# A change to a kernel

A Trainium2 kernel in raw Bass. Each change is traced through the code before it is run; then its result is given, and at the end why.

## The inputs

The reference program's inputs, by name, type and shape:

~~~text
L0_attn_x: float32 [8, 512, 256]
L0_attn_ln_w: float32 [256]
L0_attn_ln_b: float32 [256]
L0_attn_Wq: float32 [256, 256]
L0_attn_Wk: float32 [256, 256]
L0_attn_Wv: float32 [256, 512]
L0_attn_Wg: float32 [256, 512]
L0_attn_g_norm_w: float32 [128]
L0_attn_Wo: float32 [512, 256]
L0_ffn_wqkv: float32 [2, 256, 1536]
L0_ffn_q_scale: float32 [2, 64]
L0_ffn_k_scale: float32 [2, 64]
L0_ffn_wo: float32 [2, 512, 256]
L0_ffn_ln_g: float32 [2, 256]
L0_ffn_ln_b: float32 [2, 256]
L0_ffn_w1: float32 [2, 256, 1364]
L0_ffn_b1: float32 [2, 1364]
L0_ffn_w2: float32 [2, 682, 256]
L0_ffn_b2: float32 [2, 256]
L1_attn_W_DQ: float32 [256, 64]
L1_attn_W_UQ: float32 [64, 256]
L1_attn_W_QR: float32 [64, 128]
L1_attn_W_DKV: float32 [256, 64]
L1_attn_W_UK: float32 [64, 256]
L1_attn_W_UV: float32 [64, 256]
L1_attn_W_KR: float32 [256, 8]
L1_attn_W_O: float32 [256, 256]
L1_ffn_gate_w: float32 [256, 8]
L1_ffn_w1: float32 [8, 256, 1024]
L1_ffn_w2: float32 [8, 1024, 256]
~~~

## The kernel

This version passes the check below. Parts that the changes do not touch are left out, as marked.

~~~python
import concourse.bass as bass
from concourse import mybir
from contextlib import ExitStack
import numpy as np
F32 = mybir.dt.float32
BF16 = mybir.dt.bfloat16
I32 = mybir.dt.int32
ALU = mybir.AluOpType
ACT = mybir.ActivationFunctionType
AX = mybir.AxisListType
P = 128
B, T, D = 8, 512, 256
NT = T // P
DC = D // P
# ... lines 15 to 17 left out
DEPTH, HEADS, DH, WINDOW = 2, 8, 64, 128
INNER = HEADS * DH
HID = 682
HCH = 120
NHC = 6
HSZ = [min(HCH, HID - HCH * c) for c in range(NHC)]
# ... lines 24 to 26 left out
SQ24 = float(np.sqrt(np.float32(LDH + LDR)))
E, F = 8, 1024
# ... lines 29 to 37 stand in the diff
        for t in range(NT):
            j += ([("xT", t + 1)] if t + 1 < NT else []) + [("v", t)]
# ... lines 40 to 91 left out
    at, cols, firsts, before = 0, [], [], []
# ... lines 93 to 102 left out
def build(nc, I, O):
    x_d = I["x"].rearrange("b (t p) c -> b p t c", p=P)
    out_d = O.rearrange("b (t p) c -> (b t) p c", p=P)
    scratch = lambda n, s, dt=F32: nc.dram_tensor(n, s, dt, kind="Internal").ap()
    S = {
        "cur": scratch("cur_s", [B, P, NT, D]),
# ... lines 109 to 124 stand in the diff
    colsA, beforeA = ring(act_jobs(l))
    colsD, beforeD = ring(dve_jobs(l))
    ctx = ExitStack()
    with ctx:
        def sb(name, shape, dt=F32):
            return ctx.enter_context(nc.sbuf_tensor(f"L{l}_{name}", shape, dt))
        def sem(name):
            return ctx.enter_context(nc.semaphore(f"L{l}_{name}"))
# ... lines 133 to 142 left out
        for n, shape in (second if l else first) + both + layer:
# ... lines 144 to 146 left out
        St = sb("St", [P, NT, 2, DH])
        ident = sb("ident", [P, P])
        identb = sb("identb", [P, P], BF16)
        tri = sb("tri", [P, P])
# ... lines 151 to 157 stand in the diff
        z = sb("z", [P, NT, D])
        zT = sb("zT", [P, DC, T])
# ... lines 160 to 192 left out
        hT = qkT.rearrange("p c n -> p (c n)")[:, 0:NHC * T].rearrange("p (c n) -> p c n", c=NHC)
# ... lines 194 to 207 left out
        if l:
            Vaug = sb("Vaug", [P, NT, LH, 32])
            iota8 = sb("iota8", [P, NT, E])
# ... lines 211 to 217 stand in the diff
            rows_i = sb("rows_i", [P, 2 * NT], I32)
            zero_in = sem("zero_in")
        attn = z
        attnT = zT
        s2 = s_tm
# ... lines 223 to 234 left out
        loaded = sem("loaded")
# ... lines 236 to 239 left out
        def bsem(name):
            s = sem(name)
            per_batch.append(s)
            return s
        x_in = bsem("x_in")
# ... lines 245 to 249 left out
        v_step = bsem("v_step")
# ... lines 251 to 262 left out
        stores = bsem("stores")
        arrive = bsem("arrive")
        p_const = sem("p_const")
        go = {e: sem("go_" + e) for e in ("pe", "act", "dve", "pool")}
        if l == 0:
            var_first = sem("var_first")
            rstd_first = sem("rstd_first")
# ... lines 270 to 274 left out
        else:
# ... lines 276 to 278 left out
            kpad = bsem("kpad")
            lexp = bsem("lexp")
# ... lines 281 to 286 stand in the diff
        others = [n for n in W if n not in names]
        @block.sync
        def _(sp):
            for n in names:
                sp.dma_start(W[n][:], source[n]).then_inc(loaded, 16)
            if l:
                sp.dma_start(cin[:], S["cur"][0]).then_inc(loaded, 16)
            else:
                sp.dma_start(x_tm[:], x_d[0]).then_inc(loaded, 16)
            for n in others:
                sp.dma_start(W[n][:], source[n]).then_inc(loaded_rest, 16)
# ... lines 298 to 303 stand in the diff
                    sp.dma_start(s_tm[:], S["s"][b]).then_inc(x_in, 16)
                else:
                    sp.wait_ge(norm, NT)
                    sp.dma_start(x_tm[:], x_d[following]).then_inc(next_in, 16)
                for t in range(NT):
                    sp.wait_ge(outD, DJ["wo", t] + 1)
                    sp.dma_start(hB[1:P, t, :], cur[0:P - 1, t, P:D]).then_inc(shifted[t], 16)
                    if t == 0:
                        sp.dma_start(hB[0:1, 0, :], I["zrow"]).then_inc(shifted[t], 16)
                    else:
                        sp.dma_start(hB[0:1, t, :], cur[P - 1:P, t - 1, P:D]).then_inc(shifted[t], 16)
                if l == 0:
                    sp.wait_ge(outD, DJ["w2", NT - 1] + 1)
                    sp.dma_start(S["cur"][b], cur[:]).then_inc(stores, 16)
                    sp.wait_ge(outD, DJ["rout", NT - 1] + 1)
                    sp.dma_start(S["s"][b], s_tm[:]).then_inc(stores, 16)
                    sp.wait_ge(stores, 32)
                else:
# ... lines 322 to 332 stand in the diff
                sp.wait_ge(arrive, 4)
                for s in per_batch:
                    sp.sem_clear(s)
                for g in go.values():
                    sp.sem_inc(g, 1)
            with sp.Fori(0, B - 1) as b:
                batch(b, b + 1)
            batch(B - 1, B - 1)
            if l:
                sp.dma_start(S["count"], counts[:, 0, :]).then_inc(zero_in, 16)
# ... lines 343 to 349 stand in the diff
            def slotA(name):
                k = AJ[name]
                assert k == na[0], (name, k, na[0])
# ... lines 353 to 376 left out
            def latent_attention():
# ... lines 378 to 406 left out
                def values(g):
                    pe.wait_ge(masked, 4 * g + 4)
                    pe.wait_ge(outA, AJ["lv", NT - 1] + 1)
                    ps = slotA(("av", g))
                    for kt, off in enumerate(KEYS):
                        for i in range(4):
                            last = nc.tensor.matmul(ps[32 * i:32 * i + 32, kt * P:T], Vaug[:, kt, 4 * g + i, :],
                                                    Pl[:, g % 2, i, off:off + T - kt * P], start=(kt == 0), stop=(kt == NT - 1))
                    last.then_inc(mmA, 1)
# ... lines 416 to 584 left out
                    project(ps[:, 0:D], lambda c: hT[0:rows[c], c, tile_cols(t)], lambda c: W["w2"][0:rows[c], c, :], NHC).then_inc(mmD, 1)
# ... lines 586 to 613 left out
            def latent_attention():
                for t in range(NT):
                    act.wait_ge(outD, DJ["w2", t] + 1)
                    nc.scalar.activation(z[:, t, :], cur[:, t, :], ACT.Silu).then_inc(fin_silu, 1)
                for t in range(NT):
                    by_channel(("x1T", t), t)
                for t in range(NT):
                    ps = take(("lv", t))
                    nc.scalar.copy(Vaug[:, t, :, 0:LDH], ps[:, 0:D].rearrange("p (h d) -> p h d", h=LH)).then_inc(outA, 1)
                def av(g):
                    ps = take(("av", g))
                    nc.scalar.copy(aT[:, g, :], ps[:, 0:T]).then_inc(outA, 1)
                def pad_keys(g, i):
                    r = slice(32 * i, 32 * i + 32)
                    nc.scalar.copy(Kpad[r, g % 2, i, :], KT[r, g, :]).then_inc(kpad, 1)
                act.wait_ge(outD, DJ["kc", 0] + 1)
                for i in range(4):
                    pad_keys(0, i)
                act.wait_ge(outD, DJ["rt",] + 1)
                nc.scalar.activation(rt[:, 1], rt[:, 0], ACT.Exp).then_inc(a_step, 1)
                for g in range(LG):
                    for i in range(4):
                        act.wait_ge(outD, DJ["sc", 4 * g + i] + 1)
                        ph = Pl[:, g % 2, i, :]
                        nc.scalar.activation(ph, ph, ACT.Exp, scale=1.0 / SQ24).then_inc(lexp, 1)
                        if g < LG - 1:
                            pad_keys(g + 1, i)
                    if g > 0:
                        av(g - 1)
                av(LG - 1)
                for t in range(NT):
                    ps = take(("attnT", t))
                    nc.scalar.copy(attnT[:, :, t * P:(t + 1) * P], ps[:, 0:D].rearrange("p (c n) -> p c n", c=DC)).then_inc(outA, 1)
# ... lines 647 to 722 left out
        def _(pool):
            n = [0]
            def step(ins):
                n[0] += 1
                ins.then_inc(p_const, 1)
                pool.wait_ge(p_const, n[0])
            step(nc.gpsimd.memset(ident[:], 0.0))
            step(nc.gpsimd.affine_select(out=ident[:], in_=ident[:], compare_op=ALU.not_equal, fill=1.0, base=0,
                                         pattern=[[-1, P]], channel_multiplier=1))
            step(nc.gpsimd.tensor_copy(identb[:], ident[:]))
            step(nc.gpsimd.memset(tri[:], 1.0))
            step(nc.gpsimd.affine_select(out=tri[:], in_=tri[:], compare_op=ALU.is_ge, fill=0.0, base=0,
                                         pattern=[[1, P]], channel_multiplier=-1))
            step(nc.gpsimd.memset(maskw[:], 0.0))
            step(nc.gpsimd.affine_select(out=maskw[:, 0, :], in_=maskw[:, 0, :], compare_op=ALU.is_ge, fill=-1e30, base=0,
                                         pattern=[[1, P]], channel_multiplier=-1))
            step(nc.gpsimd.affine_select(out=maskw[:, 1, :], in_=maskw[:, 1, :], compare_op=ALU.is_ge, fill=-1e30, base=0,
                                         pattern=[[-1, P]], channel_multiplier=1))
            step(nc.gpsimd.memset(half[:], -0.5))
            if l:
                for e in range(E):
                    step(nc.gpsimd.memset(iota8[:, :, e:e + 1], float(E - e)))
                    step(nc.gpsimd.memset(region[:, :, e:e + 1], float(e * REG)))
# ... lines 746 to 751 stand in the diff
                step(nc.gpsimd.memset(Vaug[:], 0.0))
                step(nc.gpsimd.memset(Vaug[:, :, :, LDH:LDH + 1], 1.0))
# ... lines 754 to 762 left out
            with pool.Fori(0, B) as b:
# ... lines 764 to 779 left out
                if l:
                    norm_scale(0)
                    norm_scale(1)
                    for g in range(LG):
                        pool.wait_ge(outD, DJ["lq", g] + 1)
                        nc.gpsimd.tensor_tensor(QT[:, g, :], rm1[:, g % 2, :], rm2[:, g % 2, :], ALU.add).then_inc(lq_rdy, 1)
                    for h in range(LH):
                        pool.wait_ge(lexp, h + 1)
                        ph = Pl[:, (h // 4) % 2, h % 4, :]
                        nc.gpsimd.tensor_tensor(ph[:, 0:P], ph[:, 0:P], tri[:], ALU.mult)
                        nc.gpsimd.tensor_tensor(ph[:, 512:640], ph[:, 512:640], tri[:], ALU.mult)
                        pair = ph[:, 896:1152].rearrange("p (a n) -> p a n", a=2)
                        nc.gpsimd.tensor_tensor(pair, pair, tri[:].unsqueeze(1).broadcast_to((P, 2, P)), ALU.mult).then_inc(masked, 1)
# ... lines 793 to 803 stand in the diff
                pool.wait_ge(go["pool"], 1)
                pool.sem_clear(go["pool"])
        @block.vector
        def _(dve):
# ... lines 808 to 814 left out
            def step(ins):
                ns[0] += 1
                ins.then_inc(v_step, 1)
                dve.wait_ge(v_step, ns[0])
# ... lines 819 to 845 left out
            def router_pick(k):
# ... lines 847 to 854 left out
                else:
                    nc.vector.tensor_tensor(rt[:, 3], rt[:, 5], rt[:, 6], ALU.add).then_inc(chosen, 1)
# ... lines 857 to 860 left out
            def router_ranks():
                ps = take(("rank",))
                rank = ps[:, 0:NT * E].rearrange("p (t e) -> p t e", t=NT)
                total = ps[:, NT * E:2 * NT * E].rearrange("p (t e) -> p t e", t=NT)
                for t in range(NT):
                    step(nc.vector.tensor_tensor(counts[:, t + 1], total[:, t], counts[:, t], ALU.add))
                nc.vector.tensor_tensor(rt[:, 1], rank, counts[:, 0:NT], ALU.add).then_inc(outD, 1)
                dve.wait_ge(outD, DJ["rank",] + 1)
            def router_rows():
                step(nc.vector.tensor_tensor(rt[:, 2], rt[:, 1], region[:], ALU.add))
                for k in range(TOPK):
# ... lines 872 to 877 stand in the diff
                if t == 0:
                    dve.wait_ge(x_in, 32)
                dve.wait_ge(fin_silu, t + 1)
                step(nc.vector.tensor_tensor(z[:, t, :], z[:, t, :], s_tm[:, t, :], ALU.mult))
# ... lines 882 to 888 stand in the diff
                for t in range(NT):
                    ln_apply(t, [x_tm[:, t, :]], xn)
# ... lines 891 to 894 left out
                nc.vector.tensor_tensor(rm2[:, 0, :], ps[:, T:2 * T], W["lsin"][:], ALU.mult).then_inc(outD, 1)
# ... lines 896 to 898 left out
                for g in range(LG):
                    ps = take(("kc", g))
                    nc.vector.tensor_tensor(KT[:, g, :], ps[:, 0:T], KrT, ALU.add).then_inc(outD, 1)
# ... lines 902 to 907 left out
                for h in range(LH):
# ... lines 909 to 913 left out
                    ph = Pl[:, g % 2]
                    ps = take(("sa", h))
                    nc.vector.tensor_scalar(ph[:, i, 0:512], ps, 80.0, -80.0, ALU.min, ALU.max).then_inc(outD, 1)
                    ps = take(("sb", h))
                    nc.vector.tensor_scalar(ph[:, i, 512:1024], ps, 80.0, -80.0, ALU.min, ALU.max).then_inc(outD, 1)
                    ps = take(("sc", h))
                    nc.vector.tensor_scalar(ph[:, i, 1024:1280], ps[:, 0:256], 80.0, -80.0, ALU.min, ALU.max).then_inc(outD, 1)
# ... lines 921 to 929 left out
                        router_rows()
# ... lines 931 to 936 stand in the diff
                    nc.vector.tensor_copy(s2[:, t, :], ps[:, 0:D]).then_inc(outD, 1)
            def by_token(g):
                ps = take(("aTM", g))
                pv = ps.rearrange("p (t h d) -> p t h d", t=NT, h=4)
                rg = rd[:, :, 4 * g:4 * g + 4]
                step(nc.vector.reciprocal(rg, pv[:, :, :, LDH]))
                nc.vector.tensor_tensor(attn[:, :, 4 * g * LDH:4 * (g + 1) * LDH].rearrange("p t (h d) -> p t h d", h=4), pv[:, :, :, 0:LDH],
                                        rg.unsqueeze(3).broadcast_to((P, NT, 4, LDH)), ALU.mult).then_inc(outD, 1)
# ... lines 945 to 954 left out
            if l == 0:
                for t in range(NT):
                    nc.vector.bn_stats(stat[:, t, 0, :], x_tm[:, t, :]).then_inc(var_first, 1)
                    dve.wait_ge(var_first, 2 * t + 1)
                    nc.vector.bn_aggr(mv[:, t, :], stat[:, t, 0:1, :]).then_inc(var_first, 1)
# ... lines 960 to 966 stand in the diff
                    dve.wait_ge(rinv_rdy, t + 1)
                    nc.vector.tensor_tensor(heads(qk[:, t, :], 16), heads(qk[:, t, :], 16), per_head(rinv[:, t, :], DH), ALU.mult).then_inc(qk_rdy, 1)
                for t in range(NT):
                    ps = take(("qk", t))
                    pv = ps[:].rearrange("p (a h d) -> p a h d", a=2, h=8)
                    o1 = qk[:, t, :].rearrange("p (a h d) -> p a h d", a=2, h=8)
                    o2 = rot[:, t % 2, :].rearrange("p (a h d) -> p a h d", a=2, h=8)
                    if t >= 2:
                        dve.wait_ge(rinv_rdy, t - 1)
# ... lines 976 to 983 stand in the diff
                    if t:
# ... lines 985 to 996 left out
                if l == 0:
                    for t in range(NT):
                        ps = take(("rqk", t))
                        pv = ps[:, 0:512].rearrange("p (h a d) -> p h a d", h=8, a=2)
                        o1 = rqk[:, t, :].rearrange("p (h a d) -> p h a d", h=8, a=2)
                        o2 = rot[:, t % 2, 0:512].rearrange("p (h a d) -> p h a d", h=8, a=2)
# ... lines 1003 to 1013 left out
                        nc.vector.tensor_reduce(mx[:, u, :], heads(pA[:, colsA[AJ["S", u]]], 4)[:, :, lo:256], AX.X, ALU.max, negate=True).then_inc(mx_rdy, 1)
# ... lines 1015 to 1100 left out
                for t in range(NT):
                    ps = take(("w2", t))
                    nc.vector.tensor_tensor(cur[:, t, :], ps[:, 0:D], cur[:, t, :], ALU.add).then_inc(outD, 1)
# ... lines 1104 to 1110 left out
                if l == 0:
                    for t in range(NT):
# ... lines 1113 to 1135 stand in the diff
        k128 = sb("k128", [P, B * T // P])
        full = sb("full", [P, E, B * T // P])
        tl = sb("tl", [P, E])
        end = sb("end", [P, E + 1])
        jot = sb("jot", [P, NTILES])
        past = sb("past", [P, NTILES, E])
        tmp = sb("tmp", [P, NTILES, E])
        ex = sb("ex", [P, NTILES])
        start = sb("start", [P, NTILES])
# ... lines 1145 to 1183 stand in the diff
            def step(ins):
# ... lines 1185 to 1295 stand in the diff
            def step(ins):
                n[0] += 1
                ins.then_inc(v_step, 1)
                dve.wait_ge(v_step, n[0])
            by_expert = lambda ap: ap.unsqueeze(1).broadcast_to((P, NTILES, E))
            dve.wait_ge(const, 1)
            dve.wait_ge(cl, 16)
            step(nc.vector.tensor_tensor(full[:], cnt[:].unsqueeze(2).broadcast_to((P, E, NK)), k128[:].unsqueeze(1).broadcast_to((P, E, NK)), ALU.is_gt))
            step(nc.vector.tensor_reduce(tl[:], full[:], AX.X, ALU.add))
            step(nc.vector.memset(end[:, 0:1], 0.0))
            for e in range(E):
                step(nc.vector.tensor_tensor(end[:, e + 1:e + 2], end[:, e:e + 1], tl[:, e:e + 1], ALU.add))
            step(nc.vector.tensor_tensor(past[:], jot[:].unsqueeze(2).broadcast_to((P, NTILES, E)), by_expert(end[:, 1:E + 1]), ALU.is_ge))
            step(nc.vector.tensor_reduce(ex[:], past[:], AX.X, ALU.add))
            step(nc.vector.tensor_tensor(tmp[:], past[:], by_expert(tl[:]), ALU.mult))
            step(nc.vector.tensor_reduce(start[:], tmp[:], AX.X, ALU.add))
            step(nc.vector.tensor_tensor(start[:], jot[:], start[:], ALU.subtract))
# ... lines 1313 to 1426 stand in the diff
    ang = (np.arange(T, dtype=f)[:, None] * inv.astype(f)).astype(np.float64)
    gamma = 1.0 - 2.0 ** (-5.0 - np.arange(RH))
# ... lines 1429 to 1439 left out
    base = (hi.astype(np.float64) + 0.4 * DH) / (1.4 * DH)
# ... lines 1441 to 1460 left out
def arrange(a):
    ch = lambda w: np.ascontiguousarray(w.reshape((-1, P) + w.shape[1:]).swapaxes(0, 1))
# ... lines 1463 to 1475 left out
    w2 = np.zeros((HCH, DEPTH, NHC, D), np.float32)
# ... lines 1477 to 1501 left out
    r["w_lWq"] = wq.reshape(LAT, 2, LG, P)
    r["w_lWk"] = wk.reshape(LAT, LG, P)
    r["w_lWkr"] = wkr.reshape(DC, P, 2, P).transpose(1, 2, 0, 3)
# ... lines 1505 to 1512 stand in the diff
    import concourse.bacc as _bacc
    from concourse import mybir as _mybir
# ... lines 1515 to 1518 left out
    ins = {k: nc.dram_tensor(f"in_{k}", v.shape, _mybir.dt.from_np(v.dtype), kind="ExternalInput").ap() for k, v in arrays.items()}
# ... lines 1520 to 1523 left out
~~~

## The check

Each version is built for the chip and then run in the instruction-level simulator with its race detector on. The run must end, and the outputs must be finite and agree with the reference within bounds. A version can fail by a data race, a semaphore race, a deadlock, NaN or inf, wrong values, a read of memory that it has not written, or a refusal by the build. The simulator fills memory that was never written with NaN and refuses most reads of bytes that still belong to an earlier tile.

## Change 1, to the kernel above

~~~diff
--- before.py
+++ after.py
@@ -29,9 +29,10 @@
 FC = F // P
 TOPK = 2
 REG = B * T + P
-NTILES = (B * T * TOPK + E * (P - 1)) // P + 1
-UNROLL = 18
-assert NTILES % UNROLL == 0
+NTILES = (B * T * TOPK + E * (P - 1)) // P
+RW = D + 2
+NW = 3
+NX = 4
 def act_jobs(l):
     if l == 0:
         j = [("xT", 0)]
@@ -109,16 +110,13 @@
         "s": scratch("s_s", [B, P, NT, D]),
         "x1": scratch("x1_s", [B, P, NT, D]),
         "s2": scratch("s2_s", [B, P, NT, D]),
-        "route": scratch("route_s", [B, P, 4, NT]),
         "count": scratch("count_s", [P, E]),
-        "rows": scratch("rows_s", [E * REG + P, D]),
-        "tile": scratch("tile_s", [P, 3, E]),
-        "y": scratch("y_s", [NTILES * P, D]),
+        "rows": scratch("rows_s", [E * REG + P, RW]),
+        "acc": scratch("acc_s", [B * T + P, D]),
     }
     block_layer(nc, I, 0, x_d, S)
     block_layer(nc, I, 1, x_d, S)
-    block_moe(nc, I, S)
-    block_out(nc, S, out_d)
+    block_moe(nc, I, S, out_d)
 def block_layer(nc, I, l, x_d, S):
     AJ = {n: i for i, n in enumerate(act_jobs(l))}
     DJ = {n: i for i, n in enumerate(dve_jobs(l))}
@@ -151,7 +149,7 @@
         maskw = sb("maskw", [P, 2, P], BF16)
         half = sb("half", [P, 16])
         x_tm = sb("x_tm", [P, NT, D])
-        xn = sb("xn", [P, NT, D])
+        xn = sb("xn", [P, NT, RW if l else D])
         cur = sb("cur", [P, NT, D])
         curT = sb("curT", [P, DC, T + 1])
         hB = sb("hB", [P, NT, P])
@@ -211,7 +209,8 @@
             region = sb("region", [P, NT, E])
             before = sb("before", [P, P])
             ones = sb("ones", [P, P])
-            zrows = sb("zrows", [P, D])
+            zrows = sb("zrows", [P, RW])
+            token = sb("token", [P, NT])
             counts = sb("counts", [P, NT + 1, E])
             counts_i = sb("counts_i", [P, E], I32)
             route = sb("route", [P, 4, NT])
@@ -281,6 +280,8 @@
             masked = bsem("masked")
             chosen = bsem("chosen")
             rows_rdy = bsem("rows_rdy")
+            weight_rdy = bsem("weight_rdy")
+            first_out = sem("first_out")
             scattered = sem("scattered")
         block = ctx.enter_context(nc.Block())
         names = [n for n in W if n in ("wqkv", "fC", "fS", "qks", "rWo", "rgn")]
@@ -298,6 +299,8 @@
             sp.wait_ge(const_v, 1)
             if l:
                 sp.dma_start(S["rows"][E * REG:E * REG + P, :], zrows[:]).then_inc(zero_in, 16)
+                sp.dma_start(S["acc"][0:B * T, :].rearrange("(p n) c -> p n c", p=P), zrows[:, 0:D].unsqueeze(1).broadcast_to((P, B * T // P, D))).then_inc(zero_in, 16)
+                sp.dma_start(S["acc"][B * T:B * T + P, :], zrows[:, 0:D]).then_inc(zero_in, 16)
             def batch(b, following):
                 if l:
                     sp.dma_start(x_tm[:], x_d[b]).then_inc(x_in, 16)
@@ -322,11 +325,9 @@
                     sp.dma_start(cin[:], S["cur"][following]).then_inc(next_in, 16)
                     sp.wait_ge(x1_rdy, NT)
                     sp.dma_start(S["x1"][b], x_tm[:]).then_inc(stores, 16)
-                    sp.wait_ge(rows_rdy, 1)
-                    sp.dma_start(S["route"][b], route[:]).then_inc(stores, 16)
                     sp.wait_ge(outD, DJ["lo", NT - 1] + 1)
                     sp.dma_start(S["s2"][b], s2[:]).then_inc(stores, 16)
-                    sp.wait_ge(stores, 16 * 3)
+                    sp.wait_ge(stores, 16 * 2)
                 sp.wait_ge(next_in, 16)
                 if l:
                     sp.wait_ge(x_in, 32)
@@ -343,7 +344,7 @@
                 for e in range(E):
                     end = sp.value_load(counts_i[0:1, e:e + 1], min_val=0, max_val=B * T)
                     sp.dma_start(S["rows"][bass.ds(end + e * REG, P), :], zrows[:]).then_inc(zero_in, 16)
-                sp.wait_ge(zero_in, 16 * (E + 2))
+                sp.wait_ge(zero_in, 16 * (E + 4))
         @block.tensor
         def _(pe):
             na, nd = [0], [0]
@@ -746,6 +747,8 @@
                 step(nc.gpsimd.memset(Kpad, 0.0))
                 step(nc.gpsimd.memset(ones[:], 1.0))
                 step(nc.gpsimd.memset(zrows[:], 0.0))
+                step(nc.gpsimd.iota(zrows[:, D + 1:D + 2].bitcast(I32), [[0, 1]], base=B * T, channel_multiplier=1))
+                step(nc.gpsimd.iota(token[:], [[P, NT]], base=0, channel_multiplier=1, allow_small_or_imprecise_dtypes=True))
                 step(nc.gpsimd.memset(counts[:], 0.0))
                 step(nc.gpsimd.affine_select(out=before[:], in_=ones[:], compare_op=ALU.is_ge, fill=0.0, base=-1,
                                              pattern=[[1, P]], channel_multiplier=-1))
@@ -793,11 +796,13 @@
                         if h % 4 == 3 and h // 4 >= 2:
                             pool.wait_ge(rows_rdy, 1)
                             k = h // 4 - 2
+                            pool.wait_ge(weight_rdy, k + 1)
                             for t in range(NT):
                                 nc.gpsimd.indirect_dma_start(out=S["rows"], out_offset=bass.IndirectOffsetOnAxis(ap=rows_i[:, k * NT + t:k * NT + t + 1], axis=0),
-                                                             in_=xn[:, t, :], in_offset=None).then_inc(scattered, 16)
+                                                             in_=xn[:, t, :], in_offset=None).then_inc(scattered if k else first_out, 16)
                     pool.wait_ge(masked, LH)
-                    pool.wait_ge(scattered, b * (16 * TOPK * NT) + 16 * TOPK * NT)
+                    pool.wait_ge(first_out, b * (16 * NT) + 16 * NT)
+                    pool.wait_ge(scattered, b * (16 * NT) + 16 * NT)
                 else:
                     pool.wait_ge(rstd, 3)
                 pool.sem_inc(arrive, 1)
@@ -872,6 +877,9 @@
                     step(nc.vector.tensor_tensor(rt[:, 4], rt[:, 2], rt[:, 5 + k], ALU.mult))
                     step(nc.vector.tensor_reduce(route[:, k, :], rt[:, 4], AX.X, ALU.add))
                 nc.vector.tensor_copy(rows_i[:], route[:, 0:2, :].rearrange("p k t -> p (k t)")).then_inc(rows_rdy, 1)
+                nc.vector.tensor_copy(xn[:, :, D + 1:D + 2].bitcast(I32), token[:].unsqueeze(2))
+                nc.vector.tensor_copy(xn[:, :, D:D + 1], route[:, 2, :].unsqueeze(2)).then_inc(weight_rdy, 1)
+                step(nc.vector.tensor_scalar(token[:], token[:], float(T), None, ALU.add))
                 step(nc.vector.tensor_copy(counts[:, 0], counts[:, NT]))
                 step(nc.vector.tensor_copy(counts_i[:], counts[:, 0]))
             def gated_sum(t):
@@ -882,7 +890,7 @@
                 nc.vector.tensor_tensor(x_tm[:, t, :], x_tm[:, t, :], z[:, t, :], ALU.add).then_inc(x1_rdy, 1)
                 dve.wait_ge(x1_rdy, t + 1)
                 ln_stats(t, [x_tm[:, t, :]])
-            def latent_attention():
+            def latent_attention(batch):
                 gated_sum(NT - 1)
                 ln_variances()
                 dve.wait_ge(rstd, 2)
@@ -931,6 +939,8 @@
                     if i == 3 and g >= 2:
                         by_token(g - 2)
                 by_token(LG - 2)
+                dve.wait_ge(first_out, batch * (16 * NT) + 16 * NT)
+                nc.vector.tensor_copy(xn[:, :, D:D + 1], route[:, 3, :].unsqueeze(2)).then_inc(weight_rdy, 1)
                 by_token(LG - 1)
                 for t in range(NT):
                     ps = take(("lo", t))
@@ -960,7 +970,7 @@
                     dve.wait_ge(var_first, 2 * t + 2)
                 nc.vector.tensor_scalar(ve[:], mv[:, :, 1], EPS, None, ALU.add).then_inc(var_first, 1)
                 dve.wait_ge(rstd_first, 1)
-            with dve.Fori(0, B):
+            with dve.Fori(0, B) as b:
                 for t in range(0 if l else NT):
                     ln_apply(t, [x_tm[:, t, :]], xn)
                 def scale_qk(t):
@@ -976,8 +986,8 @@
                     dve.wait_ge(squares, t + 1)
                     nc.vector.tensor_tensor(o1, pv, Ct[:, t].unsqueeze(2).broadcast_to((P, 2, 8, DH)), ALU.mult)
                     for s in range(2):
-                        a, b = slice(32 * s, 32 * s + 32), slice(32 * (1 - s), 32 * (1 - s) + 32)
-                        nc.vector.tensor_tensor(o2[:, :, :, a], pv[:, :, :, b], St[:, t, :, a].unsqueeze(2).broadcast_to((P, 2, 8, 32)), ALU.mult)
+                        to, of = slice(32 * s, 32 * s + 32), slice(32 * (1 - s), 32 * (1 - s) + 32)
+                        nc.vector.tensor_tensor(o2[:, :, :, to], pv[:, :, :, of], St[:, t, :, to].unsqueeze(2).broadcast_to((P, 2, 8, 32)), ALU.mult)
                     nc.vector.tensor_reduce(ssq[:, t, :], heads(sq[:, t % 2, :], 16), AX.X, ALU.add).then_inc(outD, 1)
                     dve.wait_ge(outD, DJ["qk", t] + 1)
                     nc.vector.tensor_scalar(ssq[:, t, :], ssq[:, t, :], 1e-24, None, ALU.max).then_inc(ssq_rdy, 1)
@@ -1113,23 +1123,22 @@
                         ps = take(("rout", t))
                         nc.vector.tensor_tensor(s_tm[:, t, :], ps[:, 0:D], xn[:, t, :], ALU.add).then_inc(outD, 1)
                 if l:
-                    latent_attention()
+                    latent_attention(b)
                 dve.sem_inc(arrive, 1)
                 dve.wait_ge(go["dve"], 1)
                 dve.sem_clear(go["dve"])
-def block_moe(nc, I, S):
+def block_moe(nc, I, S, out_d):
     ctx = ExitStack()
     with ctx:
         def sb(name, shape, dt=F32):
             return ctx.enter_context(nc.sbuf_tensor("m_" + name, shape, dt))
         def sem(name):
             return ctx.enter_context(nc.semaphore("m_" + name))
-        w1 = sb("w1", [P, E, DC, F])
-        w2 = sb("w2", [P, E, FC, D])
+        w1 = sb("w1", [P, NW, DC * F])
+        w2 = sb("w2", [P, NW, FC * D])
         ident = sb("ident", [P, P])
-        xin = sb("xin", [P, UNROLL, D])
-        xT = sb("xT", [P, 2, DC, P])
-        h = sb("h", [P, 2, F])
+        xin = sb("xin", [P, NX, RW])
+        xT = sb("xT", [P, 2, DC * P])
         hT = sb("hT", [P, 2, F])
         y = sb("y", [P, 2, D])
         cnt = sb("cnt", [P, E])
@@ -1145,39 +1154,38 @@
         row = sb("row", [P, 2, NTILES])
         ex_i = sb("ex_i", [P, NTILES], I32)
         row_i = sb("row_i", [P, NTILES], I32)
-        shift = sb("shift", [P, 3, E])
+        x1 = sb("x1", [P, B, NT * D])
+        s2 = sb("s2", [P, B, NT * D])
+        acc = [sb(f"acc{i}", [P, NT, D]) for i in range(2)]
         ph = [ctx.enter_context(nc.psum_tensor(f"m_ph{i}", [P, F], F32)) for i in range(2)]
-        pt = ctx.enter_context(nc.psum_tensor("m_pt", [P, F], F32))
-        px = ctx.enter_context(nc.psum_tensor("m_px", [P, 512], F32))
-        py = ctx.enter_context(nc.psum_tensor("m_py", [P, 512], F32))
-        wl = [sem(f"wl{e}") for e in range(E)]
-        ready = sem("ready")
+        px = [ctx.enter_context(nc.psum_tensor(f"m_px{i}", [P, 512], F32)) for i in range(2)]
+        py = [ctx.enter_context(nc.psum_tensor(f"m_py{i}", [P, 512], F32)) for i in range(2)]
+        w1_in = [sem(f"w1_in{i}") for i in range(NW)]
+        w2_in = [sem(f"w2_in{i}") for i in range(NW)]
+        x_in = [sem(f"x_in{i}") for i in range(NX)]
         cl = sem("cl")
         const = sem("const")
         p_const = sem("p_const")
         v_step = sem("v_step")
         table = sem("table")
-        t_out = sem("t_out")
-        per_loop = []
-        def bsem(name):
-            s = sem(name)
-            per_loop.append(s)
-            return s
-        xl = [bsem(f"xl{u}") for u in range(UNROLL)]
-        seen = bsem("seen")
-        xt = bsem("xt")
-        xtc = bsem("xtc")
-        up = bsem("up")
-        gel = bsem("gel")
-        tr = bsem("tr")
-        trc = bsem("trc")
-        dn = bsem("dn")
-        yc = bsem("yc")
-        st = [bsem(f"st{i}") for i in range(2)]
-        arrive = bsem("arrive")
-        go = {e: sem("go_" + e) for e in ("pe", "act", "dve")}
+        xt = sem("xt")
+        xtc = sem("xtc")
+        half_up = sem("half_up")
+        up = sem("up")
+        gel = sem("gel")
+        dn = sem("dn")
+        yc = sem("yc")
+        scattered = sem("scattered")
+        kept_in = sem("kept_in")
+        acc_in = [sem(f"acc_in{i}") for i in range(2)]
+        silu = sem("silu")
+        gated = sem("gated")
+        total = sem("total")
+        stored = sem("stored")
         block = ctx.enter_context(nc.Block())
         NK = B * T // P
+        out_v = out_d.rearrange("(b t) p c -> b p t c", t=NT)
+        acc_v = S["acc"][0:B * T, :].rearrange("(b t p) c -> b p t c", t=NT, p=P)
         @block.gpsimd
         def _(pool):
             n = [0]
@@ -1185,111 +1193,111 @@
                 n[0] += 1
                 ins.then_inc(p_const, 1)
                 pool.wait_ge(p_const, n[0])
+            step(nc.gpsimd.iota(k128[:], [[P, NK]], base=0, channel_multiplier=0, allow_small_or_imprecise_dtypes=True))
+            step(nc.gpsimd.iota(jot[:], [[1, NTILES]], base=0, channel_multiplier=0, allow_small_or_imprecise_dtypes=True))
             step(nc.gpsimd.memset(ident[:], 0.0))
-            step(nc.gpsimd.affine_select(out=ident[:], in_=ident[:], compare_op=ALU.not_equal, fill=1.0, base=0,
-                                         pattern=[[-1, P]], channel_multiplier=1))
-            step(nc.gpsimd.iota(k128[:], [[P, NK]], base=0, channel_multiplier=0, allow_small_or_imprecise_dtypes=True))
-            step(nc.gpsimd.iota(shift[:, 1], [[REG, E]], base=0, channel_multiplier=0, allow_small_or_imprecise_dtypes=True))
-            nc.gpsimd.iota(jot[:], [[1, NTILES]], base=0, channel_multiplier=0, allow_small_or_imprecise_dtypes=True).then_inc(const, 1)
-            for e in range(E):
-                pool.wait_ge(wl[e], 32)
-                pool.sem_inc(ready, 1)
+            nc.gpsimd.affine_select(out=ident[:], in_=ident[:], compare_op=ALU.not_equal, fill=1.0, base=0,
+                                    pattern=[[-1, P]], channel_multiplier=1).then_inc(const, 1)
+            for u in range(NTILES):
+                pool.wait_ge(yc, u + 1)
+                if u >= 1:
+                    pool.wait_ge(scattered, 16 * u)
+                nc.gpsimd.indirect_dma_start(out=S["acc"], out_offset=bass.IndirectOffsetOnAxis(ap=xin[:, u % NX, D + 1:D + 2].bitcast(I32), axis=0),
+                                             in_=y[:, u % 2, :], in_offset=None, compute_op=ALU.add).then_inc(scattered, 16)
+            for b in range(B):
+                pool.wait_ge(gated, b + 1)
+                nc.gpsimd.tensor_tensor(x1[:, b, :], x1[:, b, :], s2[:, b, :], ALU.add).then_inc(total, 1)
         @block.sync
         def _(sp):
             sp.dma_start(cnt[:], S["count"]).then_inc(cl, 16)
-            sp.dma_start(w1[:, 0], I["m_w1"][0]).then_inc(wl[0], 16)
-            sp.dma_start(w2[:, 0], I["m_w2"][0]).then_inc(wl[0], 16)
             sp.wait_ge(table, 1)
-            sp.dma_start(S["tile"], shift[:]).then_inc(t_out, 16)
-            with sp.Fori(0, NTILES // UNROLL) as it:
-                for u in range(UNROLL):
-                    r = sp.value_load(row_i[0:1, bass.ds(it * UNROLL + u, 1)], min_val=0, max_val=E * REG)
-                    sp.dma_start(xin[:, u, :], S["rows"][bass.ds(r, P), :]).then_inc(xl[u], 16)
-                for u in range(UNROLL):
-                    sp.wait_ge(yc, u + 1)
-                    sp.dma_start(S["y"][bass.ds((it * UNROLL + u) * P, P), :], y[:, u % 2, :]).then_inc(st[u % 2], 16)
-                for i in range(2):
-                    sp.wait_ge(st[i], 16 * UNROLL // 2)
-                sp.wait_ge(arrive, 3)
-                for s in per_loop:
-                    sp.sem_clear(s)
-                for g in go.values():
-                    sp.sem_inc(g, 1)
-            sp.wait_ge(t_out, 16)
+            def fetch(u):
+                e = sp.value_load(ex_i[0:1, u:u + 1], min_val=0, max_val=E - 1)
+                if u >= NW:
+                    sp.wait_ge(up, u - NW + 1)
+                sp.dma_start(w1[:, u % NW, :], I["m_w1"][bass.ds(e * P, P), :]).then_inc(w1_in[u % NW], 16)
+                r = sp.value_load(row_i[0:1, u:u + 1], min_val=0, max_val=E * REG)
+                if u >= NX:
+                    sp.wait_ge(scattered, 16 * (u - NX + 1))
+                sp.dma_start(xin[:, u % NX, :], S["rows"][bass.ds(r, P), :]).then_inc(x_in[u % NX], 16)
+                if u >= NW:
+                    sp.wait_ge(dn, u - NW + 1)
+                sp.dma_start(w2[:, u % NW, :], I["m_w2"][bass.ds(e * P, P), :]).then_inc(w2_in[u % NW], 16)
+            for u in range(NTILES):
+                fetch(u)
+                if u >= 8 and u % 4 == 0 and u // 4 - 2 < B:
+                    b = u // 4 - 2
+                    sp.dma_start(x1[:, b, :], S["x1"][b].rearrange("p t c -> p (t c)")).then_inc(kept_in, 16)
+                    sp.dma_start(s2[:, b, :], S["s2"][b].rearrange("p t c -> p (t c)")).then_inc(kept_in, 16)
+            sp.wait_ge(scattered, 16 * NTILES)
+            for b in range(B):
+                if b >= 2:
+                    sp.wait_ge(silu, b - 1)
+                sp.dma_start(acc[b % 2][:], acc_v[b]).then_inc(acc_in[b % 2], 16)
+                if b >= 3:
+                    sp.wait_ge(total, b - 2)
+                    sp.dma_start(out_v[b - 3], x1[:, b - 3, :].rearrange("p (t c) -> p t c", t=NT)).then_inc(stored, 16)
+            for b in range(B - 3, B):
+                sp.wait_ge(total, b + 1)
+                sp.dma_start(out_v[b], x1[:, b, :].rearrange("p (t c) -> p t c", t=NT)).then_inc(stored, 16)
+            sp.wait_ge(stored, 16 * B)
         @block.tensor
         def _(pe):
             pe.wait_ge(const, 1)
-            pe.wait_ge(table, 1)
-            with pe.Fori(0, NTILES // UNROLL) as it:
-                e = [None] * UNROLL
-                def transpose_x(u):
-                    pe.wait_ge(xl[u], 16)
-                    if u >= 1:
-                        pe.wait_ge(xtc, u)
-                    for c in range(DC):
-                        last = nc.tensor.transpose(px[:, c * P:(c + 1) * P], xin[:, u, c * P:(c + 1) * P], ident[:])
-                    last.then_inc(xt, 1)
-                transpose_x(0)
-                for u in range(UNROLL + 2):
-                    if u < UNROLL:
-                        e[u] = pe.value_load(ex_i[0:1, bass.ds(it * UNROLL + u, 1)], min_val=0, max_val=E - 1)
-                        pe.wait_ge(ready, e[u] + 1)
-                        pe.sem_inc(seen, 1)
-                        pe.wait_ge(xtc, u + 1)
-                        if u >= 2:
-                            pe.wait_ge(gel, u - 1)
+            def transpose_x(u):
+                pe.wait_ge(x_in[u % NX], 16 * (u // NX + 1))
+                if u >= 2:
+                    pe.wait_ge(xtc, u - 1)
+                for c in range(DC):
+                    last = nc.tensor.transpose(px[u % 2][:, c * P:(c + 1) * P], xin[:, u % NX, c * P:(c + 1) * P], ident[:])
+                last.then_inc(xt, 1)
+            transpose_x(0)
+            for u in range(NTILES + 1):
+                if u < NTILES:
+                    pe.wait_ge(w1_in[u % NW], 16 * (u // NW + 1))
+                    pe.wait_ge(xtc, u + 1)
+                    if u >= 2:
+                        pe.wait_ge(gel, 2 * (u - 1))
+                    for f in range(FC):
                         for c in range(DC):
-                            for n in range(2):
-                                last = nc.tensor.matmul(ph[u % 2][:, n * 512:(n + 1) * 512], xT[:, u % 2, c, :],
-                                                        w1[:, bass.ds(e[u], 1), c, n * 512:(n + 1) * 512],
-                                                        start=(c == 0), stop=(c == DC - 1))
-                        last.then_inc(up, 1)
-                    if u + 1 < UNROLL:
-                        transpose_x(u + 1)
-                    if 1 <= u <= UNROLL:
-                        w = u - 1
-                        pe.wait_ge(gel, w + 1)
-                        if w >= 1:
-                            pe.wait_ge(trc, w)
-                        for c in range(FC):
-                            last = nc.tensor.transpose(pt[:, c * P:(c + 1) * P], h[:, w % 2, c * P:(c + 1) * P], ident[:])
-                        last.then_inc(tr, 1)
-                    if u >= 2:
-                        w = u - 2
-                        pe.wait_ge(trc, w + 1)
-                        if w >= 1:
-                            pe.wait_ge(yc, w)
-                        for c in range(FC):
-                            last = nc.tensor.matmul(py[:, 0:D], hT[:, w % 2, c * P:(c + 1) * P], w2[:, bass.ds(e[w], 1), c, :],
-                                                    start=(c == 0), stop=(c == FC - 1))
-                        last.then_inc(dn, 1)
-                pe.sem_inc(arrive, 1)
-                pe.wait_ge(go["pe"], 1)
-                pe.sem_clear(go["pe"])
+                            last = nc.tensor.matmul(ph[u % 2][:, f * P:(f + 1) * P], w1[:, u % NW, c * F + f * P:c * F + (f + 1) * P],
+                                                    xT[:, u % 2, c * P:(c + 1) * P], start=(c == 0), stop=(c == DC - 1))
+                        if f == FC // 2 - 1:
+                            last.then_inc(half_up, 1)
+                    last.then_inc(up, 1)
+                if u + 1 < NTILES:
+                    transpose_x(u + 1)
+                if u >= 1:
+                    w = u - 1
+                    pe.wait_ge(w2_in[w % NW], 16 * (w // NW + 1))
+                    pe.wait_ge(gel, 2 * (w + 1))
+                    if w >= 2:
+                        pe.wait_ge(yc, w - 1)
+                    for f in range(FC):
+                        last = nc.tensor.matmul(py[w % 2][:, 0:D], hT[:, w % 2, f * P:(f + 1) * P], w2[:, w % NW, f * D:(f + 1) * D],
+                                                start=(f == 0), stop=(f == FC - 1))
+                    last.then_inc(dn, 1)
         @block.scalar
         def _(act):
-            for u in range(UNROLL):
-                act.wait_ge(xl[u], 16)
-            for e in range(1, E):
-                act.dma_start(w1[:, e], I["m_w1"][e]).then_inc(wl[e], 16)
-                act.dma_start(w2[:, e], I["m_w2"][e]).then_inc(wl[e], 16)
-            with act.Fori(0, NTILES // UNROLL):
-                for u in range(UNROLL + 2):
-                    if u < UNROLL:
-                        act.wait_ge(up, u + 1)
-                        if u >= 2:
-                            act.wait_ge(tr, u - 1)
-                        nc.scalar.activation(h[:, u % 2, :], ph[u % 2][:], ACT.Gelu).then_inc(gel, 1)
+            for u in range(NTILES + 1):
+                if u < NTILES:
                     if u >= 2:
-                        w = u - 2
-                        act.wait_ge(dn, w + 1)
-                        if w >= 2:
-                            act.wait_ge(st[w % 2], 16 * (w // 2))
-                        nc.scalar.copy(y[:, w % 2, :], py[:, 0:D]).then_inc(yc, 1)
-                act.wait_ge(yc, UNROLL)
-                act.sem_inc(arrive, 1)
-                act.wait_ge(go["act"], 1)
-                act.sem_clear(go["act"])
+                        act.wait_ge(dn, u - 1)
+                    act.wait_ge(half_up, u + 1)
+                    nc.scalar.activation(hT[:, u % 2, 0:512], ph[u % 2][:, 0:512], ACT.Gelu).then_inc(gel, 1)
+                    act.wait_ge(up, u + 1)
+                    nc.scalar.activation(hT[:, u % 2, 512:F], ph[u % 2][:, 512:F], ACT.Gelu).then_inc(gel, 1)
+                if u >= 1:
+                    w = u - 1
+                    act.wait_ge(dn, w + 1)
+                    if w >= 2:
+                        act.wait_ge(scattered, 16 * (w - 1))
+                    nc.scalar.activation(y[:, w % 2, :], py[w % 2][:, 0:D], ACT.Copy, scale=xin[:, w % NX, D:D + 1]).then_inc(yc, 1)
+            for b in range(B):
+                act.wait_ge(acc_in[b % 2], 16 * (b // 2 + 1))
+                if b >= 2:
+                    act.wait_ge(gated, b - 1)
+                nc.scalar.activation(acc[b % 2][:], acc[b % 2][:], ACT.Silu).then_inc(silu, 1)
         @block.vector
         def _(dve):
             n = [0]
@@ -1313,114 +1321,16 @@
             step(nc.vector.tensor_scalar(row[:, 0], ex[:], float(REG), None, ALU.mult))
             step(nc.vector.scalar_tensor_tensor(out=row[:, 1], in0=start[:], scalar=float(P), in1=row[:, 0], op0=ALU.mult, op1=ALU.add))
             step(nc.vector.tensor_scalar(row_i[:], row[:, 1], float(E * REG), None, ALU.min))
-            step(nc.vector.tensor_scalar(ex_i[:], ex[:], float(E - 1), None, ALU.min))
-            step(nc.vector.tensor_scalar(shift[:, 2], end[:, 0:E], float(P), None, ALU.mult))
-            nc.vector.tensor_tensor(shift[:, 0], shift[:, 2], shift[:, 1], ALU.subtract).then_inc(table, 1)
-            with dve.Fori(0, NTILES // UNROLL):
-                for u in range(UNROLL + 1):
-                    if u < UNROLL:
-                        dve.wait_ge(xt, u + 1)
-                        if u >= 2:
-                            dve.wait_ge(up, u - 1)
-                        nc.vector.tensor_copy(xT[:, u % 2, :, :].rearrange("p c n -> p (c n)"), px[:, 0:D]).then_inc(xtc, 1)
-                    if u >= 1:
-                        w = u - 1
-                        dve.wait_ge(tr, w + 1)
-                        if w >= 2:
-                            dve.wait_ge(dn, w - 1)
-                        nc.vector.tensor_copy(hT[:, w % 2, :], pt[:]).then_inc(trc, 1)
-                dve.wait_ge(trc, UNROLL)
-                dve.sem_inc(arrive, 1)
-                dve.wait_ge(go["dve"], 1)
-                dve.sem_clear(go["dve"])
-def block_out(nc, S, out_d):
-    ctx = ExitStack()
-    with ctx:
-        def sb(name, shape, dt=F32):
-            return ctx.enter_context(nc.sbuf_tensor("o_" + name, shape, dt))
-        def sem(name):
-            return ctx.enter_context(nc.semaphore("o_" + name))
-        NB = 2
-        yk = [sb(f"y{b}", [P, TOPK, NT, D]) for b in range(B)]
-        s = [sb(f"s{i}", [P, NT, D]) for i in range(NB)]
-        x = [sb(f"x{i}", [P, NT, D]) for i in range(NB)]
-        gated = [sb(f"g{i}", [P, NT, D]) for i in range(NB)]
-        shift = sb("shift", [P, 3, E])
-        route = sb("route", [P, B, 4, NT])
-        rows = sb("rows", [P, B, 2 * NT])
-        over = sb("over", [P, B, 2 * NT])
-        step_e = sb("step_e", [P, E])
-        rows_i = sb("rows_i", [P, B, 2 * NT], I32)
-        fetched = [sem(f"in{b}") for b in range(B)]
-        gathered = [sem(f"gath{b}") for b in range(B)]
-        tables_in = sem("tables_in")
-        v_step = sem("v_step")
-        rows_rdy = sem("rows_rdy")
-        mixed = sem("mixed")
-        gate = sem("gate")
-        sums = sem("sum")
-        stored = [sem(f"st{i}") for i in range(NB)]
-        block = ctx.enter_context(nc.Block())
-        out_v = out_d.rearrange("(b t) p c -> b p t c", t=NT)
-        @block.sync
-        def _(sp):
-            sp.dma_start(shift[:], S["tile"]).then_inc(tables_in, 16)
-            sp.dma_start(route[:], S["route"].rearrange("b p k t -> p b k t")).then_inc(tables_in, 16)
-            for b in range(B + NB):
-                if b >= NB:
-                    sp.wait_ge(sums, b - NB + 1)
-                    sp.dma_start(out_v[b - NB], x[b % NB][:]).then_inc(stored[b % NB], 16)
-                if b < B:
-                    if b >= NB:
-                        sp.wait_ge(stored[b % NB], 16 * (b // NB))
-                    sp.dma_start(s[b % NB][:], S["s2"][b]).then_inc(fetched[b], 16)
-                    sp.dma_start(x[b % NB][:], S["x1"][b]).then_inc(fetched[b], 16)
-            for i in range(NB):
-                sp.wait_ge(stored[i], 16 * B // NB)
-        @block.gpsimd
-        def _(pool):
-            pool.wait_ge(rows_rdy, 1)
+            nc.vector.tensor_scalar(ex_i[:], ex[:], float(E - 1), None, ALU.min).then_inc(table, 1)
+            for u in range(NTILES):
+                dve.wait_ge(xt, u + 1)
+                if u >= 2:
+                    dve.wait_ge(up, u - 1)
+                nc.vector.tensor_copy(xT[:, u % 2, :], px[u % 2][:, 0:D]).then_inc(xtc, 1)
+            dve.wait_ge(kept_in, 32 * B)
             for b in range(B):
-                for k in range(TOPK):
-                    for t in range(NT):
-                        nc.gpsimd.indirect_dma_start(out=yk[b][:, k, t, :], out_offset=None, in_=S["y"],
-                                                     in_offset=bass.IndirectOffsetOnAxis(ap=rows_i[:, b, k * NT + t:k * NT + t + 1], axis=0))\
-                            .then_inc(gathered[b], 16)
-        @block.scalar
-        def _(act):
-            for b in range(B):
-                act.wait_ge(mixed, b + 1)
-                nc.scalar.activation(gated[b % NB][:], yk[b][:, 0], ACT.Silu).then_inc(gate, 1)
-        @block.vector
-        def _(dve):
-            n = [0]
-            def step(ins):
-                n[0] += 1
-                ins.then_inc(v_step, 1)
-                dve.wait_ge(v_step, n[0])
-            dve.wait_ge(tables_in, 32)
-            step(nc.vector.tensor_tensor(step_e[:, 1:E], shift[:, 0, 1:E], shift[:, 0, 0:E - 1], ALU.subtract))
-            step(nc.vector.tensor_scalar(rows[:], route[:, :, 0:2, :].rearrange("p b k t -> p b (k t)"), shift[:, 0, 0:1], None, ALU.add))
-            for e in range(1, E):
-                step(nc.vector.tensor_scalar(over[:], route[:, :, 0:2, :].rearrange("p b k t -> p b (k t)"), float(e * REG), step_e[:, e:e + 1], ALU.is_ge, ALU.mult))
-                step(nc.vector.tensor_tensor(rows[:], rows[:], over[:], ALU.add))
-            nc.vector.tensor_copy(rows_i[:], rows[:]).then_inc(rows_rdy, 1)
-            def mix(b):
-                dve.wait_ge(gathered[b], 16 * TOPK * NT)
-                for t in range(NT):
-                    step(nc.vector.tensor_scalar(yk[b][:, 0, t, :], yk[b][:, 0, t, :], route[:, b, 2, t:t + 1], None, ALU.mult))
-                for t in range(NT):
-                    last = nc.vector.scalar_tensor_tensor(out=yk[b][:, 0, t, :], in0=yk[b][:, 1, t, :], scalar=route[:, b, 3, t:t + 1], in1=yk[b][:, 0, t, :],
-                                                          op0=ALU.mult, op1=ALU.add)
-                last.then_inc(mixed, 1)
-            mix(0)
-            for b in range(B):
-                if b + 1 < B:
-                    mix(b + 1)
-                dve.wait_ge(gate, b + 1)
-                dve.wait_ge(fetched[b], 32)
-                step(nc.vector.tensor_tensor(gated[b % NB][:], gated[b % NB][:], s[b % NB][:], ALU.mult))
-                nc.vector.tensor_tensor(x[b % NB][:], x[b % NB][:], gated[b % NB][:], ALU.add).then_inc(sums, 1)
+                dve.wait_ge(silu, b + 1)
+                nc.vector.tensor_tensor(s2[:, b, :], s2[:, b, :], acc[b % 2][:].rearrange("p t c -> p (t c)"), ALU.mult).then_inc(gated, 1)
 def tables():
     f = np.float32
     inv = 1.0 / 10000.0 ** (np.arange(0, RDK, 2, dtype=np.float64) / RDK)
@@ -1505,8 +1415,8 @@
     r["w_lWv"] = a["L1_attn_W_UV"]
     r["w_lWo"] = ch(a["L1_attn_W_O"])
     r["w_gw"] = ch(a["L1_ffn_gate_w"])
-    r["m_w1"] = np.stack([ch(w) for w in a["L1_ffn_w1"]], 0)
-    r["m_w2"] = np.stack([ch(w) for w in a["L1_ffn_w2"]], 0)
+    r["m_w1"] = np.concatenate([ch(w).reshape(P, DC * F) for w in a["L1_ffn_w1"]], 0)
+    r["m_w2"] = np.concatenate([ch(w).reshape(P, FC * D) for w in a["L1_ffn_w2"]], 0)
     return r
 def kernel(**inputs):
     import numpy as _np
~~~

### Trace

1. Hunks in order.
 - Constants: NTILES loses its +1; RW=258, NW=3, NX=4 arrive.
 - Scratch: `rows` becomes RW wide; `acc` is added; `route`, `tile` and `y` go.
 - Layer SBUF: `xn` is RW wide for l=1; `zrows` is widened; `token` is new.
 - Semaphores: `weight_rdy` (cleared per batch) and `first_out` (never cleared).
 - SP of the layer: two zero fills of `acc`; the route store is removed; stores 32; zero_in 16*(E+4).
 - Pool of the layer: iotas into `zrows` and `token`; the scatter is split over `first_out` and `scattered`.
 - DVE of the layer: token and weight columns of `xn`, a second weight write, loop variable b, renamed slices.
 - block_moe: unrolled, weight rings of 3, x ring of 4, accumulating scatter, final gate stage. block_out is deleted and the host layouts of m_w1 and m_w2 are flattened.

2. Are 71 tiles enough? (8192+1016)/128 = 71.9, so the floor is 71. The sum of ceil(c_e/128) cannot exceed (8192 + 8*127)/128, so 71 bounds it. Unused tiles get ex=8, clipped to expert 7, and a row clipped to E*REG, where `zrows` was stored.

3. Does a padding row hit a live token? Column D+1 of `zrows` is 4096+p and its weight is 0. `acc` has 4096+128 rows, so the index stays in bounds. Expert e is padded over [c, c+128) and its last tile ends by c+127. Inside one tile the live tokens are distinct and the padding indices are distinct. The Trainium skill warns that repeated indices in one accumulating scatter lose additions; none repeat here. Across scatters, `pool.wait_ge(scattered, 16 * u)` leaves one in flight.

4. zero_in: 1 (rows) + 2 (acc) + 1 (count) + 8 (pads) = 12 = E+4. Closed.

5. Can the split scatter deadlock? DVE waits on `first_out` for b*64+64 after by_token(LG-2). Pool issues those four DMAs at k=0, needing `rows_rdy` and `weight_rdy` 1, both given in router_rows. At k=1 Pool waits for `weight_rdy` 2, which needs by_token(LG-2). The last head's `masked` increment is issued before that wait, so the `masked` count needed by values(LG-1) does not depend on it. No cycle shows. The second weight write follows all 64 counts of `first_out`, so the first DMAs have finished reading `xn`.

6. Token values: `token` starts at 128t+p and gains 512 per batch, matching `(b t p)` in `acc_v`. The add follows the copy that reads it on DVE. Whether ln_apply writes `xn` with an explicit 0:D stands in left-out lines; no guess is made.

7. MoE rings. Fetch u=3: w1 slot 0 waits for up>=1 (tile 0 used it), w2 slot 0 for dn>=1. Fetch u=4: xin slot 0 waits for scattered>=16, which follows tile 0's transpose, its ACT scale read and its index read. For u=70: up>=68, scattered>=16*67, dn>=68; each names the slot's previous tile. PE's transpose_x(u+1) needs fetch u+1, which waits at most for scatter u-3 and, through fetch u, for dn of tile u-3. Both belong to earlier PE trips, so no cycle arises.

8. PSUM: ph 2x4 KiB, px 2x2, py 2x2 gives 16 KiB, exactly the partition. ACT reads ph columns 0:512 after `half_up`, given at f=3, while PE writes 512:1024, another bank. Groups in one bank run one after another, so a later start clears no open sum. Reuse of ph waits for gel>=2*(u-1), both halves of tile u-2. px waits for xtc>=u-1, py for yc>=w-1.

9. SBUF rings on the compute side: hT waits for dn>=u-1, xT for up>=u-1, y for scattered>=16*(w-1). All cover tile minus two. The product w1_block.T @ xT gives hidden by token, which is the stationary layout of the down matmul. SBUF is near 140 KiB with x1 and s2 at 32 KiB each, far from the limit.

10. Kept loads: u=8,12,...,36 gives b=0..7, 16 DMAs, 256 = 32*B. DVE waits for the full count before reading s2; Pool reads x1 after `gated`, which follows.

11. Final stage: who still reads acc[b % 2] when it is refilled? SP runs:
 `if b >= 2: sp.wait_ge(silu, b - 1)` then `sp.dma_start(acc[b % 2][:], acc_v[b])`.
 ACT writes acc in place and increments `silu`. DVE then does `dve.wait_ge(silu, b + 1)` and reads `acc[b % 2][:]` in the multiply that increments `gated`.
 - b=0 and b=1: both buffers are filled without a wait.
 - b=2: SP waits for silu>=1, that is, ACT has finished batch 0. It then writes acc[0]. The same silu value releases DVE's read of acc[0] for batch 0. SP has waited on neither `gated` nor `total` by then.

12. Does another wait order the two? `sp.wait_ge(total, b - 2)` exists only for b>=3 and stands after the acc load of its own trip. At b=3 SP needs silu>=2 and loads acc[1], with no earlier total wait at all; DVE's read for batch 1 is gated>=2. At b=4 the total wait of trip 3 gives total>=1, so only batch 0 is known finished, while acc[0] is still read for batch 2. At b=7 the previous trip gave total>=4 (batches 0 to 3), while acc[1] belongs to batch 5. ACT's `act.wait_ge(gated, b - 1)` protects only ACT's own in-place write, after the DMA has already landed. ACT's silu for batch b-2 waited at most for gated>=b-3, which is batch b-4. So DVE's read and the DMA write are unordered from b=2 to b=7.

13. Remaining: acc_in[b % 2] has one DMA in flight, since silu b-1 follows ACT's wait on it. x1 is stored only after `total`. `stored` ends at 16*B. These close.

14. Forecast: the earlier stages trace clean on the printed lines, apart from the unseen body of ln_apply. The refill of acc[0] at b=2 waits for the Silu but not for the DVE multiply that still reads the buffer, and no path supplies that order. DMA latency may keep the numbers right, but a race detector should report a write against an unordered read.

Verdict before the run: it fails with a data race (chance of passing: 9 in 100).

### Result

The version failed with a data race.

~~~text
RaceCondition: Single-core race (core 0)
READ(m_acc0) without proper synchronization with prior op WRITE(m_acc0) that updates m_acc_in0 to 32, but this READ only waited on m_acc_in0 >= 16. The prior op is SDMA packets on HWDGE queue of SP (qSPDynamicHW) engines 0,1,2,3,4,5,6,7,8,9,10,11,12,13,14,15 (#473 on engine 0).
Prior Instruction I-6297 :  SP DMACopy wait:S[m_silu]>=1 out=[dt.float32@m_acc0_set:[[1024, 128], [256, 4], [1, 256]]] in=[dt.float32@acc_s_set+262144:[[256, 128], [32768, 4], [1, 256]]] queue=qSPDynamicHW mode=Copy oob_is_err=True cce_op=AluOpType.bypass single_packet=False ant_dge_precooked=True  update:S[m_acc_in0]+=16
Current Instruction I-9580 : DVE TensorTensor wait:S[m_silu]>=1 out=[dt.float32@m_s2_set:[[8192, 128], [1, 1024]]] in=[dt.float32@m_s2_set:[[8192, 128], [1, 1024]], dt.float32@m_acc0_set:[[1024, 128], [1, 1024]]] op=AluOpType.mult  update:S[m_gated]++1
~~~

## Trying a fix

Steps 11 and 12 found it. I-6297 is the b=2 refill of `m_acc0`, raising `acc_in0` to 32 after only `silu >= 1`; I-9580 is DVE's batch 0 multiply, also released by `silu >= 1`. The refill needs `gated`, whose count proves that read complete.

~~~diff
--- before.py
+++ after.py
@@ -1233,5 +1233,5 @@
             for b in range(B):
                 if b >= 2:
-                    sp.wait_ge(silu, b - 1)
+                    sp.wait_ge(gated, b - 1)
                 sp.dma_start(acc[b % 2][:], acc_v[b]).then_inc(acc_in[b % 2], 16)
                 if b >= 3:
~~~

At trip b, `gated >= b - 1` means DVE has finished batch b-2, the buffer's last reader, and ACT's Silu came before it. No cycle arises: that multiply needs only earlier acc loads and the kept loads, all already issued by SP. Each `acc_in` increment still follows ACT's previous wait. The message comes from the final stage, so the tile loop has likely run clean; the remaining risk is wrong values or a fault in the stores. Chance of passing: 90 in 100.

The patched version passed the check.

The run confirms that the refill now waits for DVE's multiply, and it showed no second fault; the patched version was not run on a chip. The patch cures the fault, and its wait asks for no higher count than the buffer needs. It gives up the overlap of a refill with that read. ACT's own wait on `gated` is now redundant, since `acc_in` for batch b can only arrive after it, but harmless.

## Why change 1 failed

A refill must be ordered after the buffer's last reader; the count of the engine that transforms it in place does not give that order. The rule comes from the code. Before the change each batch had its own `yk` buffer, never refilled, and the reused `s` and `x` were refilled only after `stored`, which followed their last use.

A chip is exposed too. The Trainium skill gives about 0.6 µs to the first byte on HWDGE, and its fp32 tensor_tensor formula gives (1024+151)/0.96, about 1.22 µs, for the multiply. The refill could therefore land during the read; not run.

The trace in hindsight. The forecast was right. Steps 11 and 12 decided it, and the message names the b=2 DMA and the batch 0 read.

Step 7 is incomplete: "waits at most for scatter u-3 and, through fetch u, for dn of tile u-3" omits fetch u+1's own `up` wait, which is >= u-1, tile u-2. That is still an earlier PE trip, so the absence of a cycle stands.

Step 6 left the body of ln_apply open, as it is not printed. The pass of the patched version settles it for the simulator only.

To carry over. When a change refills a buffer that several engines use in turn, check that the refilling DMA waits, directly or through other waits, for a count that is reached only after the last reader has finished. Compare the refill's wait value with the one that releases that reader.
